# A change to a kernel

A Trainium2 kernel in raw Bass. Each change is traced through the code before it is run; then its result is given, and at the end why.

## The inputs

From the reference program:

~~~python
kernel_name = 'mk_metaformer_d1_conv_nchw384_r4_bbacc4'
~~~

The reference program's inputs, by name, type and shape:

~~~text
x: float32 [4, 96, 56, 56]
L0_conv_xl: float32 [1]
L0_conv_qkv_w: float32 [288, 96]
L0_conv_proj_w: float32 [96, 96]
L0_conv_proj_b: float32 [96]
L0_ffn_gate_w: float32 [96, 4]
L0_ffn_gate_b: float32 [4]
L0_ffn_w1: float32 [4, 96, 384]
L0_ffn_b1: float32 [4, 384]
L0_ffn_w2: float32 [4, 384, 96]
L0_ffn_b2: float32 [4, 96]
~~~

## The kernel

This version passes the check below. Parts that the changes do not touch are left out, as marked.

~~~python
from contextlib import ExitStack
import numpy as np
import concourse.bass as bass
from concourse import mybir
F32 = mybir.dt.float32
F16 = mybir.dt.float16
ALU = mybir.AluOpType
ACT = mybir.ActivationFunctionType
AX = mybir.AxisListType
B, C, H, W = 4, 96, 56, 56
SP = 8
G = H // SP
GP = G + 2
N = G * G
K9 = 3 * GP
PT = 2 * W
TU = SP * W // PT
UT = TU * PT
U = B * G
T = G * TU
IMG = H * W
TOK = B * IMG
HEADS = 8
HD = C // HEADS
E = 4
HID = 4 * C
CH = HID // 128
CB = C + 1
WS = 64.0
BANK = 512
ZONE = 32
NEG = -1.0e30
def constants():
    p = np.arange(128)
    cell = (p % W) // SP + 1
    col = np.arange(GP)
    near = np.where(np.abs(col[None] - cell[:, None]) <= 1, 0.0, NEG)
    mean = (col[None] == cell[:, None]) / float(SP * SP)
    e = np.arange(E)
    below = np.tile((e[None, :] < e[:, None]).reshape(1, E * E), (128, 1))
    rank = np.tile((e - 1.5)[None], (128, 1))
    table = np.concatenate([np.eye(128), np.tile(near, (1, 3)), mean, below, rank], axis=1)
    inner = np.zeros((GP, GP))
    inner[1:-1, 1:-1] = 1.0
    row = np.tile(np.concatenate([inner.reshape(-1), np.zeros(9)]), (1, B))
    return table.astype(np.float32), row.astype(np.float32)
AW = GP * GP + 9
def build(nc, x, xtok, table, inner, wqkv, wproj, bproj, gate_w, gate_b, w1, b1, w2, b2, gates, out):
    with ExitStack() as ctx:
        def sb(name, shape, dt=F32):
            return ctx.enter_context(nc.sbuf_tensor(name, shape, dt))
        def sem(name):
            return ctx.enter_context(nc.semaphore(name))
        tab = sb("tab", [128, table.shape[1]])
        o = 0
        ident = tab[:, 0:128]
        o = 128
        near = tab[:, o:o + K9]
        o += K9
        cellmean = tab[:, o:o + GP]
        o += GP
        below = tab[:, o:o + E * E]
        o += E * E
        rankmax = tab[:, o:o + E]
        ident16 = sb("ident16", [128, 128], F16)
        wqkv_sb = sb("wqkv_sb", [C, 3 * C])
        wproj_sb = sb("wproj_sb", [CB, C])
        gate_hl = sb("gate_hl", [CB, 2 * E], F16)
        w1_hi = sb("w1_hi", [CB, E * HID], F16)
        w1_lo = sb("w1_lo", [CB, E * HID], F16)
        w2_hi = sb("w2_hi", [128, E * CH, C], F16)
        w2_lo = sb("w2_lo", [128, E * CH, C], F16)
        b2_sb = sb("b2_sb", [C, E])
        gate_st = sb("gate_st", [CB, E])
        xt = sb("xt", [PT, 2, T, CB])
        xm = xt[:, 0, :, 0:C]
        x16 = xt[:, 1, :, :].rearrange("p t c -> p (t c)").bitcast(F16)[:, 0:2 * T * C].rearrange(
            "p (t h c) -> p t h c", h=2, c=C)
        st = sb("st", [PT, T, 6])
        mom = sb("mom", [PT, 5, T])
        rstd = sb("rstd", [PT, T])
        minus_half = sb("minus_half", [PT, 1])
        sf = sb("sf", [C, GP * GP])
        aff = sb("aff", [PT, T, K9])
        affs = sb("affs", [PT, 2, T])
        aff16 = sb("aff16", [PT, T, 3 * ZONE], F16)
        affT = sb("affT", [3 * ZONE, TOK], F16)
        sft = sb("sft", [CB, B * N])
        zeros = sb("zeros", [PT, CB])
        sftT = sb("sftT", [N, B, C])
        srec = sb("srec", [N, B])
# ... lines 92 to 95 left out
        vT = sb("vT", [N, B, C])
        xhl = sb("xhl", [CB, 2, TOK], F16)
        ao = sb("ao", [N, B, C])
        aoT = sb("aoT", [CB, B, AW])
        so = sb("so", [3 * ZONE, U, C], F16)
        asm = sb("asm", [N, 3, B * HEADS])
        gl = sb("gl", [PT, T, E])
        gs = sb("gs", [PT, 4, T])
        gc = sb("gc", [PT, T, E * E])
        ga = sb("ga", [PT, 2, T, E])
        gT = sb("gT", [T * E, PT])
        big = sb("big", [128, 8 * CH * UT], F16)
        w1_st = big[0:CB, 0:2 * E * HID].bitcast(F32)
        w2_st = big[:, 2 * E * HID:2 * E * HID + 2 * E * CH * C].bitcast(F32)
        prob = big[0:N, 0:2 * B * HEADS * N].bitcast(F32).rearrange("p (b h n) -> p b h n", b=B, h=HEADS)
        probT = big[0:N, 2 * B * HEADS * N:4 * B * HEADS * N].bitcast(F32).rearrange(
            "p (b h n) -> p b h n", b=B, h=HEADS)
        HW_ = CH * UT
        h32 = [big[:, 2 * i * HW_:2 * (i + 1) * HW_].bitcast(F32).rearrange("p (c n) -> p c n", c=CH)
               for i in range(2)]
        hh = [big[:, (4 + i) * HW_:(5 + i) * HW_].rearrange("p (c n) -> p c n", c=CH) for i in range(2)]
        hl = [big[:, (6 + i) * HW_:(7 + i) * HW_].rearrange("p (c n) -> p c n", c=CH) for i in range(2)]
        gb = [sb(f"gb{i}", [C, E, UT]) for i in range(3)]
        res = [sb(f"res{i}", [C, UT]) for i in range(3)]
        acc = [sb(f"acc{i}", [C, UT]) for i in range(2)]
        ps = ctx.enter_context(nc.psum_tensor("ps", [128, 8, BANK], F32))
        names = """consts_in xt_in0 xt_in1 xm_in0 xm_in1 init_done pool_init weights_ready split_step
            moments_ready rstd_ready xn_ready sf_done sf_ready xnC_done xnC_ready
            logits_done shifted exp_ready aff_ready aff_hi aff_lo sft_done sft_ready affT_done affT_ready
            attn_pe attn_dve attn_act attn_step so_hi so_lo norm1_step norm3_step
            side_done side_read x2_ready x2_hi x2_lo xhl_ready gate_shifted gate_exp gate_ready gT_copied gates_out
            z_done hh_ready h_ready hl_ready y_done y_read sum_done unit_in0 unit_in1 unit_in2
            out_stored0 out_stored1 out_stored2""".split()
        S = {n: sem(n) for n in names}
        N_CONST = 11
        block = ctx.enter_context(nc.Block())
        def rowcols(b, r):
            return bass.ds(b * IMG + r * UT, UT)
        SIDE, Y = 7, 6
        PIX, MEAN, SCALE, TURN, GATE, GT = 2, 9, 11, 13, 20, 26
        early = {PIX + r: ("pix", r) for r in range(G)} | {TURN + r: ("turn", r) for r in range(G)}
        early |= {GATE: ("gate", 0), GT: ("gT", 0)}
        SLOTS = G * E
        CUT = 4
        order = []
        for slot in range(SLOTS):
            if slot in early:
                order.append(early[slot])
            if slot % E == 0:
                order.append(("res", slot // E))
        alone = [v for v in order if v[0] != "res"]
        def visit(b, kind, r):
            if isinstance(b, int) and b == -1:
                return alone.index((kind, r))
            if isinstance(b, int) and b == B - 1:
                return len(alone) + (B - 1) * len(order) + r
            return b * len(order) + (len(alone) + order.index((kind, r)))
        def banks_of(b):
            n = BANK // C
            return (2 * b, range(0, n)), (2 * b + 1, range(n, G))
        def buf(r):
            return r % 2 if r < G - 1 else 2
        def uses(b, r):
            return b * 3 + (r // 2 + 1) if r < G - 1 else b + 1
        @block.sync
        def _(sp):
            def load_phase1(b):
                sp.dma_start(xt[:, b % 2, :, 0:C], xtok[:, b, :, :]).then_inc(S[f"xt_in{b % 2}"], 16)
            load_phase1(0)
            for dst, src in ((tab[:], table), (wqkv_sb[:], wqkv), (wproj_sb[0:C, :], wproj),
                             (wproj_sb[C:CB, :], bproj), (gate_st[0:C, :], gate_w), (gate_st[C:CB, :], gate_b)):
                sp.dma_start(dst, src).then_inc(S["consts_in"], 16)
            load_phase1(1)
            for dst, src in ((w1_st[0:C, :], w1), (w1_st[C:CB, :], b1), (w2_st, w2), (b2_sb[:], b2)):
                sp.dma_start(dst, src).then_inc(S["consts_in"], 16)
            sp.wait_ge(S["init_done"], 1)
            sp.dma_start(aoT[C:CB, :, :], inner.rearrange("o (b n) -> o b n", b=B)).then_inc(S["consts_in"], 16)
            for b in range(2, B):
                sp.wait_ge(S["sft_done"], b - 1)
                load_phase1(b)
            def load_unit(b, r, with_gates=True):
                k_ = buf(r)
                sp.dma_start(res[k_][:], x[:, rowcols(b, r)]).then_inc(S[f"unit_in{k_}"], 16)
                sp.dma_start(gb[k_][:], gates[:, rowcols(b, r)].unsqueeze(0).to_broadcast([C, E, UT])
                             ).then_inc(S[f"unit_in{k_}"], 16)
            def store_unit(b, r):
                k_ = buf(r)
                sp.wait_ge(S["sum_done"], b * SLOTS + ((r + 1) * E + 2))
                sp.dma_start(out[:, rowcols(b, r)], res[k_][:]).then_inc(S[f"out_stored{k_}"], 16)
                sp.wait_ge(S[f"out_stored{k_}"], uses(b, r) * 16)
            sp.wait_ge(S["gates_out"], 16)
            for r in (0, 1, G - 1):
                load_unit(0, r)
            with sp.Fori(0, B - 1) as b:
                for r in range(G):
                    store_unit(b, r)
                    if r < 4:
                        load_unit(b, r + 2)
                    else:
                        if r == 4:
                            sp.wait_ge(S["gates_out"], b * 16 + 32)
                        load_unit(b + 1, r - 4 if r < G - 1 else r)
            for r in range(G):
                store_unit(B - 1, r)
                if r < 4:
                    load_unit(B - 1, r + 2)
        @block.gpsimd
        def _(pool):
            for n, (what, value) in enumerate(((xt[:, :, :, C:CB], 1.0), (minus_half[:], -0.5),
                                               (xhl[C:CB, 0, :], 1.0), (xhl[C:CB, 1, :], 0.0))):
                pool.memset(what, value).then_inc(S["pool_init"], 1)
                pool.wait_ge(S["pool_init"], n + 1)
            def inverse_deviation(n):
                pool.wait_ge(S["moments_ready"], n + 1)
                pool.tensor_tensor(rstd[:], mom[:, 4, :], minus_half[:].to_broadcast([PT, T]),
                                   ALU.pow).then_inc(S["rstd_ready"], 1)
            with pool.Fori(0, B + 1) as n:
                inverse_deviation(n)
            def high_part(img, r):
                pool.wait_ge(S["x2_ready"], img * G + (r + 1))
                pool.tensor_tensor(x16[:, r * TU:(r + 1) * TU, 0, :], xm[:, r * TU:(r + 1) * TU, :],
                                   zeros[:, 0:C].unsqueeze(1).to_broadcast([PT, TU, C]), ALU.add
                                   ).then_inc(S["x2_hi"], 1)
                pool.wait_ge(S["x2_hi"], img * G + (r + 1))
            for r in range(G):
                high_part(0, r)
            def add_experts(b, last):
                for r in range(G):
                    for e in range(E):
                        if not last and r * E + e == MEAN:
                            inverse_deviation(b + (B + 1))
                        if not last and 0 <= r * E + e - SCALE - 1 < G:
                            high_part(b + 1, r * E + e - SCALE - 1)
                        n = b * SLOTS + (r * E + e)
                        pool.wait_ge(S["y_read"], n + 2)
                        pool.wait_ge(S["sum_done"], n + 2)
                        pool.tensor_tensor(res[buf(r)][:], res[buf(r)][:], acc[e % 2][:], ALU.add
                                           ).then_inc(S["sum_done"], 1)
            with pool.Fori(0, B - 1) as b:
                add_experts(b, False)
            add_experts(B - 1, True)
        @block.scalar
        def _(act):
            act.wait_ge(S["init_done"], 1)
            for b in range(B):
                for r in range(G):
                    act.wait_ge(S["xnC_done"], b * G + r + 1)
                    act.copy(xnC[:, r * UT:(r + 1) * UT], ps[0:C, 3 + r % 2, 0:UT]).then_inc(S["xnC_ready"], 1)
                act.wait_ge(S["shifted"], b + 1)
                act.activation(aff[:], aff[:], ACT.Exp, scale=float(C) ** -0.5).then_inc(S["exp_ready"], 1)
                act.wait_ge(S["aff_ready"], b + 1)
                for zone in (0, 2):
                    act.copy(aff16[:, :, zone * ZONE:zone * ZONE + K9], aff[:]).then_inc(S["aff_hi"], 1)
                for r in range(G):
                    act.wait_ge(S["affT_done"], b * G + r + 1)
                    act.copy(affT[:, rowcols(b, r)], ps[0:3 * ZONE, r % 2, 0:UT // 2].bitcast(F16)
                             ).then_inc(S["affT_ready"], 1)
            act.wait_ge(S["attn_pe"], 3)
            act.copy(k.rearrange("p (a h) n -> p a (h n)", h=2), ps[0:HD, 4:8, 0:2 * B * N]
                     ).then_inc(S["attn_act"], 1)
            act.wait_ge(S["attn_dve"], 5)
            act.activation(prob, prob, ACT.Exp, scale=float(HD) ** -0.5).then_inc(S["attn_act"], 1)
            for b in range(B):
                act.wait_ge(S["attn_pe"], 9 + b)
# ... lines 260 to 266 left out
            def side(b, slot, img):
                r = slot - TURN
                if 0 <= r < G:
                    n = visit(b, "turn", r)
                    act.wait_ge(S["side_done"], n + 1)
                    act.copy(xhl[0:C, :, rowcols(img, r)],
                             ps[0:C, SIDE, 0:UT].bitcast(F16).rearrange("p (h n) -> p h n", h=2)
                             ).then_inc(S["side_read"], 1)
                if slot == GATE + 1:
                    act.wait_ge(S["gate_shifted"], img + 1)
                    act.activation(gl[:], gl[:], ACT.Exp, scale=1.0 / WS).then_inc(S["gate_exp"], 1)
                if slot == GT:
                    n = visit(b, "gT", 0)
                    act.wait_ge(S["side_done"], n + 1)
                    act.copy(gT[:], ps[0:T * E, SIDE, 0:PT]).then_inc(S["side_read"], 1)
                    act.wait_ge(S["side_read"], n + 1)
                    act.dma_start(gates[:, bass.ds(img * IMG, IMG)].rearrange("e (t p) -> t e p", p=PT),
                                  gT[:]).then_inc(S["gates_out"], 16)
            def hidden(i, e):
                z = ps[:, CH * (e % 2):CH * (e % 2) + CH, 0:UT]
                act.wait_ge(S["z_done"], i + 1)
                act.wait_ge(S["y_done"], i)
                act.activation(hh[e % 2], z, ACT.Gelu, scale=1.0 / WS).then_inc(S["hh_ready"], 1)
                act.activation(h32[e % 2], z, ACT.Gelu, scale=1.0 / WS).then_inc(S["h_ready"], 1)
            def load_image(img):
                for part, (t0, t1) in enumerate(((0, CUT * TU), (CUT * TU, T))):
                    act.dma_start(xm[:, t0:t1, :], xtok[:, bass.ds(img, 1), t0:t1, :].rearrange(
                        "p o t c -> p (o t) c")).then_inc(S[f"xm_in{part}"], 16)
            act.wait_ge(S["sft_done"], B - 1)
            load_image(0)
            for slot in range(SLOTS):
                side(-1, slot, 0)
            act.wait_ge(S["z_done"], 1)
            act.activation(hh[0], ps[:, 0:CH, 0:UT], ACT.Gelu, scale=1.0 / WS).then_inc(S["hh_ready"], 1)
            act.activation(h32[0], ps[:, 0:CH, 0:UT], ACT.Gelu, scale=1.0 / WS).then_inc(S["h_ready"], 1)
            with act.Fori(0, B - 1) as b:
                act.wait_ge(S["x2_lo"], b * G + G)
# ... lines 304 to 310 left out
        def _(dve):
            class Steps:
                def __init__(self, name):
                    self.sem, self.base, self.n = S[name], 0, 0
                def image(self, b, per):
                    assert self.n in (0, per), self.n
                    self.base, self.n = b * per, 0
                def mark(self, ins):
                    ins.then_inc(self.sem, 1)
                    self.n += 1
                def settle(self):
                    dve.wait_ge(self.sem, self.base + self.n)
                def link(self, ins):
                    self.mark(ins)
                    self.settle()
            s = Steps("split_step")
            s.mark(dve.memset(sf[:], 0.0))
            s.mark(dve.memset(zeros[:], 0.0))
            s.mark(dve.memset(aff16[:], 0.0))
            s.mark(dve.memset(so[:], 0.0))
            for n, (name, start) in enumerate((("y_done", 1), ("y_read", 1), ("h_ready", 1), ("sum_done", 2))):
                dve.memset(asm[:, 0, n:n + 1], 0.0).then_inc(S[name], start)
            s.settle()
            dve.memset(aoT[:], 0.0).then_inc(S["init_done"], 1)
            dve.wait_ge(S["consts_in"], 16 * N_CONST)
            s.mark(dve.tensor_copy(ident16[:], ident))
            for hi, lo, src in ((gate_hl[:, 0:E], gate_hl[:, E:2 * E], gate_st[:]), (w1_hi[:], w1_lo[:], w1_st),
                                (w2_hi[:].rearrange("p a c -> p (a c)"), w2_lo[:].rearrange("p a c -> p (a c)"),
                                 w2_st)):
                s.link(dve.tensor_scalar(hi, src, WS, None, ALU.mult))
                s.mark(dve.scalar_tensor_tensor(out=lo, in0=src, scalar=WS, in1=hi, op0=ALU.mult,
                                                op1=ALU.subtract))
            s.settle()
            dve.tensor_scalar(b2_sb[:], b2_sb[:], WS, None, ALU.mult).then_inc(S["weights_ready"], 1)
            dve.wait_ge(S["weights_ready"], 1)
            dve.wait_ge(S["pool_init"], 4)
            def moments(s, eps):
                me, mo, qe, qo = (st[:, :, i] for i in (1, 4, 2, 5))
                s.mark(dve.tensor_tensor(mom[:, 1, :], me, mo, ALU.subtract))
                s.mark(dve.tensor_tensor(mom[:, 0, :], me, mo, ALU.add))
                s.link(dve.tensor_tensor(mom[:, 2, :], qe, qo, ALU.add))
                s.mark(dve.scalar_tensor_tensor(out=mom[:, 3, :], in0=mom[:, 1, :], scalar=0.25,
                                                in1=mom[:, 1, :], op0=ALU.mult, op1=ALU.mult))
                s.mark(dve.tensor_scalar(mom[:, 0, :], mom[:, 0, :], 0.5, None, ALU.mult))
                s.link(dve.tensor_scalar(mom[:, 2, :], mom[:, 2, :], 1.0 / C, eps, ALU.mult, ALU.add))
                dve.tensor_tensor(mom[:, 4, :], mom[:, 3, :], mom[:, 2, :], ALU.add).then_inc(
                    S["moments_ready"], 1)
            def per_token(v, t0, t1):
                return v[:, t0:t1].unsqueeze(2).to_broadcast([PT, t1 - t0, C])
            def centre(img, r0, r1):
                t0, t1 = r0 * TU, r1 * TU
                return dve.tensor_tensor(img[:, t0:t1, :], img[:, t0:t1, :], per_token(mom[:, 0, :], t0, t1),
                                         ALU.subtract)
            def scale(img, r, ready):
                t0, t1 = r * TU, (r + 1) * TU
                dve.tensor_tensor(img[:, t0:t1, :], img[:, t0:t1, :], per_token(rstd, t0, t1), ALU.mult
                                  ).then_inc(ready, 1)
            s = Steps("norm1_step")
            def image(b):
                return xt[:, b % 2, :, 0:C]
            def statistics(b):
                dve.wait_ge(S[f"xt_in{b % 2}"], 16 * (b // 2 + 1))
                for t in range(T):
                    ins = dve.bn_stats(st[:, t, :], image(b)[:, t, :])
                s.link(ins)
                moments(s, 1e-6)
                s.mark(centre(image(b), 0, G))
            def finish_norm(b):
                s.settle()
                dve.wait_ge(S["rstd_ready"], b + 1)
                for r in range(G):
                    scale(image(b), r, S["xn_ready"])
            statistics(0)
            finish_norm(0)
            for b in range(B):
                dve.wait_ge(S["sf_done"], b + 1)
                dve.tensor_copy(sf[:, GP:GP * (G + 1)], ps[0:C, 2, 0:G * GP]).then_inc(S["sf_ready"], 1)
                if b + 1 < B:
                    statistics(b + 1)
                dve.wait_ge(S["logits_done"], b + 1)
                cut = 4 * TU
                for bank, t0, t1 in ((5, 0, cut), (6, cut, T)):
                    s.mark(dve.tensor_tensor(
                        aff[:, t0:t1, :],
                        ps[0:PT, bank, 0:(t1 - t0) * K9].rearrange("p (t n) -> p t n", n=K9),
                        near[0:PT, :].unsqueeze(1).to_broadcast([PT, t1 - t0, K9]), ALU.add))
                s.settle()
                s.link(dve.tensor_reduce(affs[:, 0, :], aff[:], AX.X, ALU.max))
                dve.tensor_tensor(aff[:], aff[:], affs[:, 0, :].unsqueeze(2).to_broadcast([PT, T, K9]),
                                  ALU.subtract).then_inc(S["shifted"], 1)
                dve.wait_ge(S["exp_ready"], b + 1)
                s.link(dve.tensor_reduce(affs[:, 1, :], aff[:], AX.X, ALU.add))
                s.link(dve.reciprocal(affs[:, 1, :], affs[:, 1, :]))
                dve.tensor_tensor(aff[:], aff[:], affs[:, 1, :].unsqueeze(2).to_broadcast([PT, T, K9]),
                                  ALU.mult).then_inc(S["aff_ready"], 1)
                if b + 1 < B:
                    finish_norm(b + 1)
                dve.wait_ge(S["aff_hi"], b * 2 + 1)
                dve.tensor_tensor(aff16[:, :, ZONE:ZONE + K9], aff[:], aff16[:, :, 0:K9],
                                  ALU.subtract).then_inc(S["aff_lo"], 1)
                dve.wait_ge(S["sft_done"], b + 1)
                dve.tensor_copy(sft[:, bass.ds(b * N, N)].rearrange("p (i j) -> p i j", j=G),
                                ps[0:CB, 7, 0:GP * GP].rearrange("p (i j) -> p i j", j=GP)[:, 1:G + 1, 1:G + 1]
                                ).then_inc(S["sft_ready"], 1)
            s = Steps("attn_step")
            def grid(bank, rows, cols, n):
                return ps[0:rows, bank, 0:n * cols].rearrange("p (b c) -> p b c", b=n)
            dve.wait_ge(S["attn_pe"], 1)
            sT = grid(0, N, CB, B)
            s.link(dve.tensor_scalar(srec[:], sT[:, :, C], 1e-12, None, ALU.add))
            s.link(dve.reciprocal(srec[:], srec[:]))
            dve.tensor_tensor(sftT[:], sT[:, :, 0:C], srec[:].unsqueeze(2).to_broadcast([N, B, C]),
                              ALU.mult).then_inc(S["attn_dve"], 1)
            dve.wait_ge(S["attn_pe"], 2)
            dve.tensor_copy(sfn[:], grid(1, C, N, B)).then_inc(S["attn_dve"], 1)
# ... lines 426 to 432 left out
            def stat(i):
                return asm[:, i, :].rearrange("p (b h) -> p b h", b=B)
            s.link(dve.tensor_reduce(stat(0), sc, AX.X, ALU.max))
            dve.tensor_tensor(prob, sc, stat(0).unsqueeze(3).to_broadcast([N, B, HEADS, N]),
                              ALU.subtract).then_inc(S["attn_dve"], 1)
            dve.wait_ge(S["attn_act"], 2)
            s.link(dve.tensor_reduce(stat(1), prob, AX.X, ALU.add))
            s.link(dve.reciprocal(asm[:, 2, :], asm[:, 1, :]))
            dve.wait_ge(S["attn_pe"], 6)
            dve.tensor_copy(probT.rearrange("p b h n -> p b (h n)"), ps[0:N, 0:4, 0:HEADS * N]
                            ).then_inc(S["attn_dve"], 1)
            dve.wait_ge(S["attn_pe"], 7)
            dve.tensor_tensor(ao[:].rearrange("p b (h d) -> p (b h) d", h=HEADS),
                              ps[0:N, 4, 0:B * C].rearrange("p (g d) -> p g d", d=HD),
                              asm[:, 2, :].unsqueeze(2).to_broadcast([N, B * HEADS, HD]),
                              ALU.mult).then_inc(S["attn_dve"], 1)
            dve.wait_ge(S["attn_pe"], 8)
            for b in range(B):
# ... lines 451 to 463 left out
            PER = 24
            def side_first(b, slot, img):
                r = slot - PIX
                if 0 <= r < G:
                    if r == 0:
                        s.image(img, PER)
                    if r in (0, CUT):
                        dve.wait_ge(S[f"xm_in{r // CUT}"], img * 16 + 16)
                    dve.wait_ge(S["side_done"], visit(b, "pix", r) + 1)
                    rows = xm[:, r * TU:(r + 1) * TU, :]
                    dve.tensor_tensor(rows, rows, ps[0:PT, SIDE, 0:TU * C].rearrange("p (t c) -> p t c", c=C),
                                      ALU.add).then_inc(S["side_read"], 1)
            def side_last(b, slot, img):
# ... lines 477 to 483 left out
                if slot == MEAN:
                    moments(s, 1e-5)
                    dve.wait_ge(S["moments_ready"], img + (B + 1))
                for k_, (r0, r1) in enumerate(((0, 2), (2, 4), (4, G))):
                    if slot == MEAN + k_:
# ... lines 489 to 512 left out
            def over_experts(v):
                return v.unsqueeze(2).to_broadcast([PT, T, E])
            def gate_logits(b, img):
                n = visit(b, "gate", 0)
                dve.wait_ge(S["side_done"], n + 1)
                dve.tensor_reduce(gl[:], ps[0:PT, SIDE, 0:2 * T * E].rearrange("p (t h e) -> p t e h", h=2, e=E),
                                  AX.X, ALU.add).then_inc(S["side_read"], 1)
                dve.wait_ge(S["side_read"], n + 1)
                s.link(dve.tensor_reduce(gs[:, 0, :], gl[:], AX.X, ALU.max))
                dve.tensor_tensor(gl[:], gl[:], over_experts(gs[:, 0, :]), ALU.subtract
                                  ).then_inc(S["gate_shifted"], 1)
            pair = gc[:].rearrange("p t (e j) -> p t e j", e=E)
            def gate_probabilities(img):
                dve.wait_ge(S["gate_exp"], img + 1)
                s.link(dve.tensor_reduce(gs[:, 1, :], gl[:], AX.X, ALU.add))
                s.link(dve.reciprocal(gs[:, 1, :], gs[:, 1, :]))
                s.link(dve.tensor_tensor(gl[:], gl[:], over_experts(gs[:, 1, :]), ALU.mult))
            def gate_pairs():
                s.link(dve.tensor_tensor(pair, gl[:].unsqueeze(2).to_broadcast([PT, T, E, E]),
                                         gl[:].unsqueeze(3).to_broadcast([PT, T, E, E]), ALU.is_ge))
                s.link(dve.tensor_tensor(gc[:], gc[:], below[0:PT, :].unsqueeze(1).to_broadcast([PT, T, E * E]),
                                         ALU.mult))
            def gate_ranks():
                s.mark(dve.tensor_reduce(ga[:, 0, :, :], pair, AX.X, ALU.add))
                s.link(dve.tensor_reduce(ga[:, 1, :, :], gc[:].rearrange("p t (e j) -> p t j e", e=E), AX.X,
                                         ALU.add))
                s.link(dve.tensor_tensor(ga[:, 0, :, :], ga[:, 0, :, :], ga[:, 1, :, :], ALU.subtract))
            def gate_chosen():
                s.link(dve.tensor_tensor(ga[:, 0, :, :], ga[:, 0, :, :],
                                         rankmax[0:PT, :].unsqueeze(1).to_broadcast([PT, T, E]), ALU.is_lt))
                s.link(dve.tensor_tensor(gl[:], gl[:], ga[:, 0, :, :], ALU.mult))
            def gate_weights():
                s.link(dve.tensor_reduce(gs[:, 2, :], gl[:], AX.X, ALU.add))
                s.link(dve.tensor_scalar(gs[:, 2, :], gs[:, 2, :], WS, WS * 1e-9, ALU.mult, ALU.add))
                s.link(dve.reciprocal(gs[:, 2, :], gs[:, 2, :]))
                dve.tensor_tensor(gl[:], gl[:], over_experts(gs[:, 2, :]), ALU.mult
                                  ).then_inc(S["gate_ready"], 1)
            def low_part(i, e):
                dve.wait_ge(S["h_ready"], i + 2)
                dve.tensor_tensor(hl[e % 2], h32[e % 2], hh[e % 2], ALU.subtract).then_inc(S["hl_ready"], 1)
            def residual(b, r):
                dve.wait_ge(S[f"unit_in{buf(r)}"], uses(b, r) * 32)
                dve.wait_ge(S["side_done"], visit(b, "res", r) + 1)
                dve.tensor_tensor(res[buf(r)][:], res[buf(r)][:], ps[0:C, SIDE, 0:UT], ALU.add
                                  ).then_inc(S["side_read"], 1)
            def weigh(i, r, e):
                dve.wait_ge(S["y_done"], i + 2)
                dve.wait_ge(S["sum_done"], i + 1)
                dve.scalar_tensor_tensor(out=acc[e % 2][:], in0=ps[0:C, Y, 0:UT], scalar=b2_sb[:, e:e + 1],
                                         in1=gb[buf(r)][:, e, :], op0=ALU.add, op1=ALU.mult
                                         ).then_inc(S["y_read"], 1)
            def experts(b, last):
# ... lines 565 to 582 left out
            with dve.Fori(0, B - 1) as b:
                experts(b, False)
            s.image(0, PER)
            experts(B - 1, True)
        @block.tensor
        def _(pe):
            pe.wait_ge(S["consts_in"], 16 * N_CONST)
            pe.wait_ge(S["weights_ready"], 1)
            for b in range(B):
                for r in range(G):
                    pe.wait_ge(S["xn_ready"], b * G + r + 1)
                    for j in range(TU):
                        ins = pe.matmul(ps[0:C, 2, r * GP:(r + 1) * GP], xt[:, b % 2, r * TU + j, 0:C],
                                        cellmean[0:PT, :], start=(j == 0), stop=(j == TU - 1))
                    if r == G - 1:
                        ins.then_inc(S["sf_done"], 1)
                    if r >= 2:
                        pe.wait_ge(S["xnC_ready"], b * G + r - 1)
                    for j in range(TU):
                        ins = pe.transpose(ps[0:C, 3 + r % 2, j * PT:(j + 1) * PT],
                                           xt[:, b % 2, r * TU + j, 0:C], ident[0:PT, 0:PT])
                    ins.then_inc(S["xnC_done"], 1)
                pe.wait_ge(S["sf_ready"], b + 1)
                for r in range(G):
                    pe.wait_ge(S["xnC_ready"], b * G + r + 1)
                    for j in range(TU):
                        t = r % 4 * TU + j
                        c0 = r * UT + j * PT
                        ins = pe.matmul(ps[0:PT, 5 + r // 4, t * K9:(t + 1) * K9], xnC[:, c0:c0 + PT],
                                        sf[:, r * GP:r * GP + K9], start=True, stop=True)
                ins.then_inc(S["logits_done"], 1)
                pe.wait_ge(S["aff_ready"], b + 1)
                pe.matmul(ps[0:CB, 7, 0:GP * GP], zeros[:], ident[0:PT, 0:GP * GP], start=True, stop=False,
                          skip_group_check=True)
                for t in range(T):
                    r = t // TU
                    ins = pe.matmul(ps[0:CB, 7, r * GP:r * GP + K9], xt[:, b % 2, t, :], aff[:, t, :],
                                    start=False, stop=(t == T - 1), skip_group_check=True)
                ins.then_inc(S["sft_done"], 1)
                pe.wait_ge(S["aff_hi"], b * 2 + 2)
                pe.wait_ge(S["aff_lo"], b + 1)
                for r in range(G):
                    if r >= 2:
                        pe.wait_ge(S["affT_ready"], b * G + r - 1)
                    for j in range(TU):
                        ins = pe.transpose(ps[0:3 * ZONE, r % 2, j * PT // 2:(j + 1) * PT // 2].bitcast(F16),
                                           aff16[:, r * TU + j, :], ident16[0:PT, 0:PT])
                    ins.then_inc(S["affT_done"], 1)
                pe.wait_ge(S["sft_ready"], b + 1)
                pe.wait_ge(S["affT_ready"], b * G + G)
            for b in range(B):
                ins = pe.transpose(ps[0:N, 0, b * CB:(b + 1) * CB], sft[:, b * N:(b + 1) * N], ident[0:CB, 0:CB])
            ins.then_inc(S["attn_pe"], 1)
            pe.wait_ge(S["attn_dve"], 1)
            for b in range(B):
                ins = pe.transpose(ps[0:C, 1, b * N:(b + 1) * N], sftT[:, b, :], ident[0:N, 0:N])
            ins.then_inc(S["attn_pe"], 1)
            pe.wait_ge(S["attn_dve"], 2)
# ... lines 641 to 660 left out
            for b in range(B):
                for h in range(HEADS):
                    ins = pe.transpose(ps[0:N, b, h * N:(h + 1) * N], prob[:, b, h, :], ident[0:N, 0:N])
            ins.then_inc(S["attn_pe"], 1)
            pe.wait_ge(S["attn_dve"], 6)
# ... lines 666 to 682 left out
            def side(b, slot, img):
                if slot not in early:
                    return
                kind, r = early[slot]
                n = visit(b, kind, r)
                if not isinstance(n, int) or n > 0:
                    pe.wait_ge(S["side_read"], n)
                if kind == "pix":
                    for j in range(TU):
                        ins = pe.matmul(ps[0:PT, SIDE, j * C:(j + 1) * C],
                                        affT[:, bass.ds(img * IMG + (r * UT + j * PT), PT)],
                                        so[:, bass.ds(img * G + r, 1), :].rearrange("p o c -> p (o c)"),
                                        start=True, stop=True)
                elif kind == "turn":
                    pe.wait_ge(S["x2_hi"], img * G + (r + 1))
                    pe.wait_ge(S["x2_lo"], img * G + (r + 1))
                    for half in range(2):
                        for j in range(TU):
                            c0 = (half * UT + j * PT) // 2
                            ins = pe.transpose(ps[0:C, SIDE, c0:c0 + PT // 2].bitcast(F16),
                                               x16[:, r * TU + j, half, :], ident16[0:PT, 0:PT])
                elif kind == "gate":
                    for t in range(T):
                        for half in range(2):
                            ins = pe.matmul(ps[0:PT, SIDE, t * 2 * E:(t + 1) * 2 * E],
                                            xhl[:, half, bass.ds(img * IMG + t * PT, PT)], gate_hl[:],
                                            start=(half == 0), stop=(half == 1))
                else:
                    pe.wait_ge(S["gate_ready"], img + 1)
                    ins = pe.transpose(ps[0:T * E, SIDE, 0:PT], gl[:].rearrange("p t e -> p (t e)"),
                                       ident[0:PT, 0:PT])
                ins.then_inc(S["side_done"], 1)
            def residual(b, r):
                pe.wait_ge(S["side_read"], visit(b, "res", r))
                pe.matmul(ps[0:C, SIDE, 0:UT], so[:, bass.ds(b * G + r, 1), :].rearrange("p o c -> p (o c)"),
                          affT[:, rowcols(b, r)], start=True, stop=True).then_inc(S["side_done"], 1)
            def first_layer(b, r, e):
                for c in range(CH):
                    w0 = e * HID + c * 128
                    for n, (ww, half) in enumerate(((w1_hi, 0), (w1_hi, 1), (w1_lo, 0))):
                        ins = pe.matmul(ps[:, CH * (e % 2) + c, 0:UT], ww[:, w0:w0 + 128],
                                        xhl[:, half, rowcols(b, r)], start=(n == 0), stop=(n == 2))
                ins.then_inc(S["z_done"], 1)
            def second_layer(i, e):
                y = ps[0:C, Y, 0:UT]
                pe.wait_ge(S["y_read"], i + 1)
                pe.wait_ge(S["hh_ready"], i + 1)
                for c in range(CH):
                    pe.matmul(y, w2_hi[:, e * CH + c, :], hh[e % 2][:, c, :], start=(c == 0), stop=False)
                    pe.matmul(y, w2_lo[:, e * CH + c, :], hh[e % 2][:, c, :], start=False, stop=False)
                pe.wait_ge(S["hl_ready"], i + 1)
                for c in range(CH):
                    ins = pe.matmul(y, w2_hi[:, e * CH + c, :], hl[e % 2][:, c, :], start=False,
                                    stop=(c == CH - 1))
                ins.then_inc(S["y_done"], 1)
# ... lines 738 to 758 left out
def kernel(x, L0_conv_xl, L0_conv_qkv_w, L0_conv_proj_w, L0_conv_proj_b, L0_ffn_gate_w, L0_ffn_gate_b, L0_ffn_w1,
# ... lines 760 to 762 left out
    def lay(a):
        return np.ascontiguousarray(np.asarray(a))
# ... lines 765 to 782 left out
    args = [nc.dram_tensor(n, a.shape, mybir.dt.from_np(a.dtype), kind="ExternalInput").ap()
            for n, a in arrays.items()]
    gates = nc.dram_tensor("gates", [E, TOK], F32, kind="Internal").ap()
    out = nc.dram_tensor("out", [C, TOK], F32, kind="ExternalOutput").ap()
# ... lines 787 to 790 left out
~~~

## The check

Each version is built for the chip and then run in the instruction-level simulator with its race detector on. The run must end, and the outputs must be finite and agree with the reference within bounds. A version can fail by a data race, a semaphore race, a deadlock, NaN or inf, wrong values, a read of memory that it has not written, or a refusal by the build. The simulator fills memory that was never written with NaN and refuses most reads of bytes that still belong to an earlier tile.

## Change 1, to the kernel above

~~~diff
--- before.py
+++ after.py
@@ -73,8 +73,8 @@
         b2_sb = sb("b2_sb", [C, E])
         gate_st = sb("gate_st", [CB, E])
         xt = sb("xt", [PT, 2, T, CB])
-        xm = xt[:, 0, :, 0:C]
-        x16 = xt[:, 1, :, :].rearrange("p t c -> p (t c)").bitcast(F16)[:, 0:2 * T * C].rearrange(
+        xm = xt[:, 1, :, 0:C]
+        x16 = xt[:, 0, :, :].rearrange("p t c -> p (t c)").bitcast(F16)[:, 0:2 * T * C].rearrange(
             "p (t h c) -> p t h c", h=2, c=C)
         st = sb("st", [PT, T, 6])
         mom = sb("mom", [PT, 5, T])
@@ -104,12 +104,15 @@
         gc = sb("gc", [PT, T, E * E])
         ga = sb("ga", [PT, 2, T, E])
         gT = sb("gT", [T * E, PT])
-        big = sb("big", [128, 8 * CH * UT], F16)
+        STAGED = 2 * E * (HID + CH * C)
+        big = sb("big", [128, max(8 * CH * UT, STAGED + 2 * T * CB)], F16)
         w1_st = big[0:CB, 0:2 * E * HID].bitcast(F32)
         w2_st = big[:, 2 * E * HID:2 * E * HID + 2 * E * CH * C].bitcast(F32)
         prob = big[0:N, 0:2 * B * HEADS * N].bitcast(F32).rearrange("p (b h n) -> p b h n", b=B, h=HEADS)
         probT = big[0:N, 2 * B * HEADS * N:4 * B * HEADS * N].bitcast(F32).rearrange(
             "p (b h n) -> p b h n", b=B, h=HEADS)
+        images = [xt[:, 0, :, :], xt[:, 1, :, :],
+                  big[0:PT, STAGED:STAGED + 2 * T * CB].bitcast(F32).rearrange("p (t c) -> p t c", c=CB)]
         HW_ = CH * UT
         h32 = [big[:, 2 * i * HW_:2 * (i + 1) * HW_].bitcast(F32).rearrange("p (c n) -> p c n", c=CH)
                for i in range(2)]
@@ -119,7 +122,7 @@
         res = [sb(f"res{i}", [C, UT]) for i in range(3)]
         acc = [sb(f"acc{i}", [C, UT]) for i in range(2)]
         ps = ctx.enter_context(nc.psum_tensor("ps", [128, 8, BANK], F32))
-        names = """consts_in xt_in0 xt_in1 xm_in0 xm_in1 init_done pool_init weights_ready split_step
+        names = """consts_in xa_in0 xa_in1 xa_in2 xb_in0 xb_in1 xb_in2 xm_in0 xm_in1 init_done pool_init weights_ready weights_step zeros_step
             moments_ready rstd_ready xn_ready sf_done sf_ready xnC_done xnC_ready
             logits_done shifted exp_ready aff_ready aff_hi aff_lo sft_done sft_ready affT_done affT_ready
             attn_pe attn_dve attn_act attn_step so_hi so_lo norm1_step norm3_step
@@ -128,6 +131,10 @@
             out_stored0 out_stored1 out_stored2""".split()
         S = {n: sem(n) for n in names}
         N_CONST = 11
+        N_POOL = 5
+        CUT = 4
+        def image(b):
+            return images[b % 3]
         block = ctx.enter_context(nc.Block())
         def rowcols(b, r):
             return bass.ds(b * IMG + r * UT, UT)
@@ -136,7 +143,6 @@
         early = {PIX + r: ("pix", r) for r in range(G)} | {TURN + r: ("turn", r) for r in range(G)}
         early |= {GATE: ("gate", 0), GT: ("gT", 0)}
         SLOTS = G * E
-        CUT = 4
         order = []
         for slot in range(SLOTS):
             if slot in early:
@@ -160,7 +166,9 @@
         @block.sync
         def _(sp):
             def load_phase1(b):
-                sp.dma_start(xt[:, b % 2, :, 0:C], xtok[:, b, :, :]).then_inc(S[f"xt_in{b % 2}"], 16)
+                for part, t0, t1 in (("a", 0, CUT * TU), ("b", CUT * TU, T)):
+                    sp.dma_start(image(b)[:, t0:t1, 0:C], xtok[:, b, t0:t1, :]
+                                 ).then_inc(S[f"x{part}_in{b % 3}"], 16)
             load_phase1(0)
             for dst, src in ((tab[:], table), (wqkv_sb[:], wqkv), (wproj_sb[0:C, :], wproj),
                              (wproj_sb[C:CB, :], bproj), (gate_st[0:C, :], gate_w), (gate_st[C:CB, :], gate_b)):
@@ -170,8 +178,9 @@
                 sp.dma_start(dst, src).then_inc(S["consts_in"], 16)
             sp.wait_ge(S["init_done"], 1)
             sp.dma_start(aoT[C:CB, :, :], inner.rearrange("o (b n) -> o b n", b=B)).then_inc(S["consts_in"], 16)
-            for b in range(2, B):
-                sp.wait_ge(S["sft_done"], b - 1)
+            load_phase1(2)
+            for b in range(3, B):
+                sp.wait_ge(S["sft_done"], b - 2)
                 load_phase1(b)
             def load_unit(b, r, with_gates=True):
                 k_ = buf(r)
@@ -201,8 +210,9 @@
                     load_unit(B - 1, r + 2)
         @block.gpsimd
         def _(pool):
-            for n, (what, value) in enumerate(((xt[:, :, :, C:CB], 1.0), (minus_half[:], -0.5),
-                                               (xhl[C:CB, 0, :], 1.0), (xhl[C:CB, 1, :], 0.0))):
+            for n, (what, value) in enumerate(((minus_half[:], -0.5), (xt[:, :, :, C:CB], 1.0),
+                                               (images[2][:, :, C:CB], 1.0), (xhl[C:CB, 0, :], 1.0),
+                                               (xhl[C:CB, 1, :], 0.0))):
                 pool.memset(what, value).then_inc(S["pool_init"], 1)
                 pool.wait_ge(S["pool_init"], n + 1)
             def inverse_deviation(n):
@@ -237,12 +247,16 @@
         @block.scalar
         def _(act):
             act.wait_ge(S["init_done"], 1)
-            for b in range(B):
+            def channel_major(b):
                 for r in range(G):
                     act.wait_ge(S["xnC_done"], b * G + r + 1)
                     act.copy(xnC[:, r * UT:(r + 1) * UT], ps[0:C, 3 + r % 2, 0:UT]).then_inc(S["xnC_ready"], 1)
+            channel_major(0)
+            for b in range(B):
                 act.wait_ge(S["shifted"], b + 1)
                 act.activation(aff[:], aff[:], ACT.Exp, scale=float(C) ** -0.5).then_inc(S["exp_ready"], 1)
+                if b + 1 < B:
+                    channel_major(b + 1)
                 act.wait_ge(S["aff_ready"], b + 1)
                 for zone in (0, 2):
                     act.copy(aff16[:, :, zone * ZONE:zone * ZONE + K9], aff[:]).then_inc(S["aff_hi"], 1)
@@ -292,7 +306,7 @@
                 for part, (t0, t1) in enumerate(((0, CUT * TU), (CUT * TU, T))):
                     act.dma_start(xm[:, t0:t1, :], xtok[:, bass.ds(img, 1), t0:t1, :].rearrange(
                         "p o t c -> p (o t) c")).then_inc(S[f"xm_in{part}"], 16)
-            act.wait_ge(S["sft_done"], B - 1)
+            act.wait_ge(S["sft_done"], 2)
             load_image(0)
             for slot in range(SLOTS):
                 side(-1, slot, 0)
@@ -323,7 +337,7 @@
                 def link(self, ins):
                     self.mark(ins)
                     self.settle()
-            s = Steps("split_step")
+            s = Steps("zeros_step")
             s.mark(dve.memset(sf[:], 0.0))
             s.mark(dve.memset(zeros[:], 0.0))
             s.mark(dve.memset(aff16[:], 0.0))
@@ -332,18 +346,6 @@
                 dve.memset(asm[:, 0, n:n + 1], 0.0).then_inc(S[name], start)
             s.settle()
             dve.memset(aoT[:], 0.0).then_inc(S["init_done"], 1)
-            dve.wait_ge(S["consts_in"], 16 * N_CONST)
-            s.mark(dve.tensor_copy(ident16[:], ident))
-            for hi, lo, src in ((gate_hl[:, 0:E], gate_hl[:, E:2 * E], gate_st[:]), (w1_hi[:], w1_lo[:], w1_st),
-                                (w2_hi[:].rearrange("p a c -> p (a c)"), w2_lo[:].rearrange("p a c -> p (a c)"),
-                                 w2_st)):
-                s.link(dve.tensor_scalar(hi, src, WS, None, ALU.mult))
-                s.mark(dve.scalar_tensor_tensor(out=lo, in0=src, scalar=WS, in1=hi, op0=ALU.mult,
-                                                op1=ALU.subtract))
-            s.settle()
-            dve.tensor_scalar(b2_sb[:], b2_sb[:], WS, None, ALU.mult).then_inc(S["weights_ready"], 1)
-            dve.wait_ge(S["weights_ready"], 1)
-            dve.wait_ge(S["pool_init"], 4)
             def moments(s, eps):
                 me, mo, qe, qo = (st[:, :, i] for i in (1, 4, 2, 5))
                 s.mark(dve.tensor_tensor(mom[:, 1, :], me, mo, ALU.subtract))
@@ -365,29 +367,49 @@
                 t0, t1 = r * TU, (r + 1) * TU
                 dve.tensor_tensor(img[:, t0:t1, :], img[:, t0:t1, :], per_token(rstd, t0, t1), ALU.mult
                                   ).then_inc(ready, 1)
+            def split_weights():
+                s = Steps("weights_step")
+                dve.wait_ge(S["consts_in"], 16 * N_CONST)
+                s.mark(dve.tensor_copy(ident16[:], ident))
+                for hi, lo, src in ((gate_hl[:, 0:E], gate_hl[:, E:2 * E], gate_st[:]),
+                                    (w1_hi[:], w1_lo[:], w1_st),
+                                    (w2_hi[:].rearrange("p a c -> p (a c)"),
+                                     w2_lo[:].rearrange("p a c -> p (a c)"), w2_st)):
+                    s.link(dve.tensor_scalar(hi, src, WS, None, ALU.mult))
+                    s.mark(dve.scalar_tensor_tensor(out=lo, in0=src, scalar=WS, in1=hi, op0=ALU.mult,
+                                                    op1=ALU.subtract))
+                s.settle()
+                dve.tensor_scalar(b2_sb[:], b2_sb[:], WS, None, ALU.mult).then_inc(S["weights_ready"], 1)
+                dve.wait_ge(S["weights_ready"], 1)
             s = Steps("norm1_step")
-            def image(b):
-                return xt[:, b % 2, :, 0:C]
             def statistics(b):
-                dve.wait_ge(S[f"xt_in{b % 2}"], 16 * (b // 2 + 1))
-                for t in range(T):
-                    ins = dve.bn_stats(st[:, t, :], image(b)[:, t, :])
+                for part, t0, t1 in (("a", 0, CUT * TU), ("b", CUT * TU, T)):
+                    dve.wait_ge(S[f"x{part}_in{b % 3}"], 16 * (b // 3 + 1))
+                    for t in range(t0, t1):
+                        ins = dve.bn_stats(st[:, t, :], image(b)[:, t, 0:C])
                 s.link(ins)
                 moments(s, 1e-6)
-                s.mark(centre(image(b), 0, G))
+                dve.wait_ge(S["moments_ready"], b + 1)
+                s.mark(centre(image(b)[:, :, 0:C], 0, G))
             def finish_norm(b):
                 s.settle()
                 dve.wait_ge(S["rstd_ready"], b + 1)
                 for r in range(G):
-                    scale(image(b), r, S["xn_ready"])
+                    scale(image(b)[:, :, 0:C], r, S["xn_ready"])
+            def grid_ready(b):
+                dve.wait_ge(S["sf_done"], b + 1)
+                dve.tensor_copy(sf[:, GP:GP * (G + 1)], ps[0:C, 2, 0:G * GP]).then_inc(S["sf_ready"], 1)
             statistics(0)
             finish_norm(0)
-            for b in range(B):
-                dve.wait_ge(S["sf_done"], b + 1)
-                dve.tensor_copy(sf[:, GP:GP * (G + 1)], ps[0:C, 2, 0:G * GP]).then_inc(S["sf_ready"], 1)
+            split_weights()
+            grid_ready(0)
+            for b in range(B):
                 if b + 1 < B:
                     statistics(b + 1)
                 dve.wait_ge(S["logits_done"], b + 1)
+                if b > 0:
+                    dve.wait_ge(S["aff_hi"], 2 * b)
+                    dve.wait_ge(S["aff_lo"], b)
                 cut = 4 * TU
                 for bank, t0, t1 in ((5, 0, cut), (6, cut, T)):
                     s.mark(dve.tensor_tensor(
@@ -398,13 +420,16 @@
                 s.link(dve.tensor_reduce(affs[:, 0, :], aff[:], AX.X, ALU.max))
                 dve.tensor_tensor(aff[:], aff[:], affs[:, 0, :].unsqueeze(2).to_broadcast([PT, T, K9]),
                                   ALU.subtract).then_inc(S["shifted"], 1)
+                if b + 1 < B:
+                    finish_norm(b + 1)
                 dve.wait_ge(S["exp_ready"], b + 1)
                 s.link(dve.tensor_reduce(affs[:, 1, :], aff[:], AX.X, ALU.add))
                 s.link(dve.reciprocal(affs[:, 1, :], affs[:, 1, :]))
                 dve.tensor_tensor(aff[:], aff[:], affs[:, 1, :].unsqueeze(2).to_broadcast([PT, T, K9]),
                                   ALU.mult).then_inc(S["aff_ready"], 1)
                 if b + 1 < B:
-                    finish_norm(b + 1)
+                    grid_ready(b + 1)
+                dve.wait_ge(S["aff_ready"], b + 1)
                 dve.wait_ge(S["aff_hi"], b * 2 + 1)
                 dve.tensor_tensor(aff16[:, :, ZONE:ZONE + K9], aff[:], aff16[:, :, 0:K9],
                                   ALU.subtract).then_inc(S["aff_lo"], 1)
@@ -587,21 +612,21 @@
         @block.tensor
         def _(pe):
             pe.wait_ge(S["consts_in"], 16 * N_CONST)
-            pe.wait_ge(S["weights_ready"], 1)
-            for b in range(B):
+            def cells_and_channels(b):
                 for r in range(G):
                     pe.wait_ge(S["xn_ready"], b * G + r + 1)
                     for j in range(TU):
-                        ins = pe.matmul(ps[0:C, 2, r * GP:(r + 1) * GP], xt[:, b % 2, r * TU + j, 0:C],
+                        ins = pe.matmul(ps[0:C, 2, r * GP:(r + 1) * GP], image(b)[:, r * TU + j, 0:C],
                                         cellmean[0:PT, :], start=(j == 0), stop=(j == TU - 1))
                     if r == G - 1:
                         ins.then_inc(S["sf_done"], 1)
-                    if r >= 2:
+                    if b * G + r >= 2:
                         pe.wait_ge(S["xnC_ready"], b * G + r - 1)
                     for j in range(TU):
                         ins = pe.transpose(ps[0:C, 3 + r % 2, j * PT:(j + 1) * PT],
-                                           xt[:, b % 2, r * TU + j, 0:C], ident[0:PT, 0:PT])
+                                           image(b)[:, r * TU + j, 0:C], ident[0:PT, 0:PT])
                     ins.then_inc(S["xnC_done"], 1)
+            def logits(b):
                 pe.wait_ge(S["sf_ready"], b + 1)
                 for r in range(G):
                     pe.wait_ge(S["xnC_ready"], b * G + r + 1)
@@ -611,25 +636,37 @@
                         ins = pe.matmul(ps[0:PT, 5 + r // 4, t * K9:(t + 1) * K9], xnC[:, c0:c0 + PT],
                                         sf[:, r * GP:r * GP + K9], start=True, stop=True)
                 ins.then_inc(S["logits_done"], 1)
+            cells_and_channels(0)
+            logits(0)
+            for b in range(B):
+                if b + 1 < B:
+                    cells_and_channels(b + 1)
                 pe.wait_ge(S["aff_ready"], b + 1)
+                pe.wait_ge(S["pool_init"], N_POOL)
+                if b > 0:
+                    pe.wait_ge(S["sft_ready"], b)
                 pe.matmul(ps[0:CB, 7, 0:GP * GP], zeros[:], ident[0:PT, 0:GP * GP], start=True, stop=False,
                           skip_group_check=True)
                 for t in range(T):
                     r = t // TU
-                    ins = pe.matmul(ps[0:CB, 7, r * GP:r * GP + K9], xt[:, b % 2, t, :], aff[:, t, :],
+                    ins = pe.matmul(ps[0:CB, 7, r * GP:r * GP + K9], image(b)[:, t, :], aff[:, t, :],
                                     start=False, stop=(t == T - 1), skip_group_check=True)
                 ins.then_inc(S["sft_done"], 1)
+                if b + 1 < B:
+                    logits(b + 1)
                 pe.wait_ge(S["aff_hi"], b * 2 + 2)
                 pe.wait_ge(S["aff_lo"], b + 1)
+                if b == 0:
+                    pe.wait_ge(S["weights_ready"], 1)
                 for r in range(G):
-                    if r >= 2:
+                    if b * G + r >= 2:
                         pe.wait_ge(S["affT_ready"], b * G + r - 1)
                     for j in range(TU):
                         ins = pe.transpose(ps[0:3 * ZONE, r % 2, j * PT // 2:(j + 1) * PT // 2].bitcast(F16),
                                            aff16[:, r * TU + j, :], ident16[0:PT, 0:PT])
                     ins.then_inc(S["affT_done"], 1)
-                pe.wait_ge(S["sft_ready"], b + 1)
-                pe.wait_ge(S["affT_ready"], b * G + G)
+            pe.wait_ge(S["sft_ready"], B)
+            pe.wait_ge(S["affT_ready"], B * G)
             for b in range(B):
                 ins = pe.transpose(ps[0:N, 0, b * CB:(b + 1) * CB], sft[:, b * N:(b + 1) * N], ident[0:CB, 0:CB])
             ins.then_inc(S["attn_pe"], 1)
~~~

### Trace

1. Hunks in order.
   - `xm` moves to `xt[:, 1]`, `x16` to `xt[:, 0]`.
   - `big` grows. `images` has three entries, the third a view of `big` from `STAGED`.
   - Semaphores: `xa_in0..2`, `xb_in0..2`, `weights_step`, `zeros_step` replace `xt_in0/1`, `split_step`. `N_POOL = 5`; `CUT` and `image` move up.
   - Sync: split loads into three buffers; image 3 waits for `sft_done` 1.
   - Pool: five memsets.
   - Scalar: `channel_major(b + 1)` sits between Exp and `aff_ready`; the first `xm` load waits for `sft_done` 2.
   - Vector: weight split moved after `finish_norm(0)`; `finish_norm` and `grid_ready` placed earlier; new waits on `moments_ready`, `aff_hi`, `aff_lo`, `aff_ready`.
   - Tensor: cells of image b+1 go before the sft sum of b, logits of b+1 after it; the waits for banks 0, 1, 3, 4 and 7 change.

2. Sizes. G=7, GP=9, N=49, K9=27, TU=4, UT=448, T=28, CB=97. `STAGED` = 2·4·(384+288) = 5376 F16. `w1_st` covers 0:3072 and `w2_st` 3072:5376, so the view starts where the staged weights end. It has 2·28·97 = 5432 elements, ending at 10808; the old size was 10752. Growth is 112 bytes per partition. The view starts at byte 10752, a multiple of 4, and bitcasts to 2716 floats = 28·97. The semaphore list has 63 names, under the 256 on the core, of which some are reserved.

3. Can later users of `big` hit image 2? `prob` covers 0:3136, `probT` 3136:6272, so `probT` crosses 5376. It is written after `attn_pe` 6, and the tensor queue issues attention only after all four sft sums. The Trainium skill states that matmuls complete in program order. `prob` over the staged weights comes after `weights_ready`. The column memset is covered by `pe.wait_ge(S["pool_init"], N_POOL)`, ahead of the same chain. No overlap in time.

4. Image slots: 0→xt0, 1→xt1, 2→big, 3→xt0. Image 3's load waits for `sft_done` 1, the last read of image 0. Its statistics wait is 16·(3//3+1)=32 on each of `xa_in0` and `xb_in0`; image 0's 16 on each was consumed long before. Each semaphore has one DMA in flight, so the mixed-completion warning does not apply.

5. Does `load_image(0)` overwrite something live? It writes `xt[:, 1]`, last holding image 1, whose last reader raises `sft_done` to 2. `x16` in xt0 overwrites image 3 and its ones column, but only after `x2_ready`, downstream of attention. Parts of `side_last` and of the later image loads are left out and cannot be judged; their aliases remain two disjoint halves of `xt`.

6. Removed front waits. The tensor engine used `weights_ready` and, transitively, `pool_init`. Now:
   - `ident` and `cellmean`: `consts_in` 176. Eleven DMAs supply it, the last gated by `init_done`, which no tensor work gates.
   - `zeros` and sf edges: memsets settled on `zeros_step` before `init_done`; the vector engine's later increments carry the order.
   - ones columns: `pool_init` 5 before the first 97-column read; all five memsets are counted.
   - `ident16`: `weights_ready` at b=0, before the affT transposes.
   - `near`: read by the vector engine after `split_weights` waited for the constants.
   - `minus_half`: written and waited for by Pool itself.

7. Vector order of norms. `bn_stats` runs 0..15 then 16..27, with the last one linked; the queue is strict FIFO. `moments` settles its inputs and the new `moments_ready` wait orders its last reads. Could Pool overwrite `rstd` while `scale` reads it? Pool's trip b+1 needs `moments_ready` b+2 from `statistics(b+1)`. That follows `grid_ready(b)`, whose `sf_done` b+1 needs every `xn_ready` of image b. True for b=0 (calls in sequence) and b=3 (`grid_ready(2)` through `grid_ready(3)` straddle the statistics in the same way).

8. Banks 3 and 4. At b=1, r=0 the tensor engine writes bank 3 after `xnC_ready` 6, yet bank 3 was last used by r=6 of image 0, whose copy is number 7. Is that copy unordered? `logits(0)` ran before and waited for `b * G + r + 1` = 7. At b=3, r=0 the weak wait is 20 while `logits(2)` has waited for 21. Inside an image r−1 covers the use two rows back. This one closes through a different wait from the one beside it.

9. Banks 0 and 1 have the same odd-G problem. At i=7 the wait is `affT_ready` 6, but bank 0 was last read by copy 7. The end-of-image wait was removed. Before these transposes comes `pe.wait_ge(S["aff_hi"], b * 2 + 2)` = 4. The scalar engine makes increments 3 and 4 after issuing all seven affT copies of image 0, and its queue is strict FIFO, each increment firing on completion. Thus `aff_hi` 4 implies copy 7. At b=3 the value is 8, implying 21 copies. At i=8, bank 1's last copy is number 6 and the wait is 7.

10. Other banks.
   - Bank 2: cells(b+1) follows `logits(b)`, which waited for `sf_ready` b+1.
   - Banks 5 and 6: logits(b+1) follows `aff_ready` b+1, after the settled vector reads.
   - Bank 7: the zero matmul waits for `sft_ready` b. Its start clears the bits for the accumulation, as needed.
   - Attention reuses banks after `sft_ready` 4 and `affT_ready` 28.

11. SBUF reuse.
   - `xnC` for b+1 is written after `shifted` b+1, which implies `logits_done` b+1.
   - `sf` is rewritten after the same `logits_done`.
   - `aff` is rewritten after `aff_hi` 2b, `aff_lo` b, and `sft_done` b, waited for at the end of the previous trip.
   - `aff16` zones 0 and 2 are written after the scalar engine has waited for all seven `affT_done`; zone 1 follows `aff_hi` 2b+1.
   - `affs` row 1 is protected by the new `aff_ready` wait.

12. Is there a cycle? At b=0: logits_done 1 → shifted 1 → vector finishes norm 1, scalar does Exp. Scalar then needs `xnC_done` 8 to 14, given by tensor cells(1), which needs only `xn_ready` and `xnC_ready`. Vector raises `aff_ready` 1, then waits for `sf_done` 2 from those cells and raises `sf_ready` 2. Tensor runs sft, logits(1), then needs `aff_hi` 2 and `aff_lo` 1. Scalar gives the copies after channel_major(1) and `aff_ready` 1, and the vector engine follows. Then `sft_done` 1 frees the copy to `sft`. The middle trip repeats this; b=2 needs image 3, loaded from `sft_done` 1. At b=3 the b+1 branches drop out together on all three engines.

13. Operands: `image(b)[:, t, :]` is [112, 97], the image transposes' inputs [112, 96], all float32 in SBUF from partition 0. The split DMA takes equal [112, 16, 96] and [112, 12, 96] shapes. All legal.

14. Weighing: no unordered access, cycle or unwritten read was found. The riskiest new access is the b=1, r=0 transpose into bank 0 with `affT_ready` one short; `aff_hi` 4 plus scalar FIFO order closes it. The remaining doubt is in the left-out lines and in how strictly the detector credits same-engine order. The forecast is a pass.

Verdict before the run: it passes the check (chance of passing: 86 in 100).

### Result

The version passed the check.

## Why change 1 passed

A near version failed with a data race:

~~~text
RaceCondition: Single-core race (core 0)
WRITE(aff) without proper synchronization with prior op READ(aff) which is DVE instruction #219, but this WRITE is only synchronized with DVE instructions through #218.
Prior Instruction I-1414 : DVE TensorTensor wait:S[aff_hi]>=5 out=[dt.float16@aff16_set+32:[[2688, 112], [96, 28], [1, 27]]] in=[dt.float32@aff_set:[[756, 112], [1, 756]], dt.float16@aff16_set:[[2688, 112], [96, 28], [1, 27]]] op=AluOpType.subtract  update:S[aff_lo]++1
[cut]
~~~

From that version to this one:

~~~diff
--- before.py
+++ after.py
@@ -410,4 +410,5 @@
                 if b > 0:
                     dve.wait_ge(S["aff_hi"], 2 * b)
+                    dve.wait_ge(S["aff_lo"], b)
                 cut = 4 * TU
                 for bank, t0, t1 in ((5, 0, cut), (6, cut, T)):
~~~

The tightest place is the reuse of `aff` at the start of the last trip. In trip 2 the vector engine reads `aff` for the low halves, under `aff_hi` 2·2+1 = 5, and raises `aff_lo` to 3. In trip 3 it overwrites `aff` with the masked logits.

Before the change, the tensor engine waited for `aff_lo` ahead of the next image's logits, so `logits_done` carried that order. Now `logits(b + 1)` is issued before `pe.wait_ge(S["aff_lo"], b + 1)`, so neither `logits_done` 4 nor `sft_done` 3 implies `aff_lo` 3. `aff_hi` 6 counts only scalar copies.

The new `dve.wait_ge(S["aff_lo"], b)` restores the order. The near version lacks only that line. Its message names the subtract waiting for `S[aff_hi]>=5` as the prior read and says the write is synchronized one instruction short, through #218 of #219.

Trips 1 and 2 are likely not reported because `statistics(b + 1)` runs there and its `s.link` waits settle later vector instructions. Trip 3 skips it under `if b + 1 < B`.

The rule comes from the message: a vector-engine write needs a wait or an explicit drain that covers the earlier read, even one on the same engine.

On a chip. No chip run of this version is shown, and a pass in the simulator leaves that open.

The trace in hindsight. The forecast was right. Step 11 decided it: it lists `aff_hi` 2b, `aff_lo` b and `sft_done` b before `aff` is rewritten, though it does not say that `aff_lo` alone covers the vector read in the last trip. Step 14 names bank 0 as riskiest; steps 8 and 9 recount correctly (waits of 6 against copy 7).

Step 7 is false at "True for b=0 … and b=3": `statistics(4)` is never called, and the fifth `moments_ready` comes from `moments(s, 1e-5)` at `MEAN`, after `sf_done` 4 was awaited in `grid_ready(3)`.

Step 5 rested partly on left-out lines for `x2_ready` and the later image loads. The pass settles in the simulator step 14's doubt about same-engine order.

To carry over. When a software pipeline moves the next image's work ahead of a cross-engine wait, recheck each buffer reuse that the wait protected indirectly, especially in the last trip, where guarded code with its own waits drops out.
